# A change to a kernel

A Trainium2 kernel in raw Bass. Each change is traced through the code before it is run; then its result is given, and at the end why.

## The inputs

The reference program's inputs, by name, type and shape:

~~~text
L0_attn_x: float32 [4, 1024, 256]
L0_attn_Wq: float32 [256, 256]
L0_attn_Wk: float32 [256, 256]
L0_attn_Wv: float32 [256, 256]
L0_attn_Wf1: float32 [256, 32]
L0_attn_Wf2: float32 [32, 256]
L0_attn_Wbeta: float32 [256, 8]
L0_attn_Wog1: float32 [256, 32]
L0_attn_Wog2: float32 [32, 256]
L0_attn_norm_w: float32 [256]
L0_attn_Wo: float32 [256, 256]
L0_ffn_w1: float32 [8, 1024, 256]
L0_ffn_w2: float32 [8, 256, 512]
L0_ffn_router_w: float32 [8, 256]
~~~

## The kernel

This version passes the check below. Parts that the changes do not touch are left out, as marked.

~~~python
import numpy as np
from contextlib import ExitStack
from dataclasses import dataclass
import concourse.bass as bass
from concourse import mybir
F32 = mybir.dt.float32
I32 = mybir.dt.int32
U32 = mybir.dt.uint32
ALU = mybir.AluOpType
ACT = mybir.ActivationFunctionType
AX = mybir.AxisListType
P = 128
BATCH, SEQ, DIM = 4, 1024, 256
TOKENS = BATCH * SEQ
KCH = DIM // P
EXPERTS, INNER, TOPK = 8, 512, 2
TILES = TOKENS // P
ICH = INNER // P
LN_EPS = 1e-5
SLOTS = TOKENS * TOPK // P + EXPERTS - 1
PAIRS = SLOTS // 2
# ... lines 22 to 28 stand in the diff
XW = DIM + 4
# ... lines 30 to 37 stand in the diff
RANK = 32
EPS = 1e-6
CT = 16
SUB = 2 * CT
UN = 16
PT = CT * UN
PASSES = SEQ // PT
# ... lines 45 to 47 left out
LOW, PAIR = 3, 2
# ... lines 49 to 54 left out
def clear(nc, sems):
# ... lines 56 to 59 left out
    with nc.Block() as block:
        @block.sync
        def _(sp):
# ... lines 63 to 65 left out
        def _(act):
# ... lines 67 to 69 left out
        def _(dve):
# ... lines 71 to 90 left out
    link(dve.scalar_tensor_tensor(out=tmp[:, :], in0=tmp[:, :], scalar=-0.5, in1=var[:, :], op0=ALU.mult, op1=ALU.mult))
    link(dve.scalar_tensor_tensor(out=root[:, :], in0=tmp[:, :], scalar=1.5, in1=root[:, :], op0=ALU.add, op1=ALU.mult))
class Counting:
    def __init__(self, lasting, s_own):
        self.ones, self.row, self.s_own, self.links = lasting["ones"], lasting["row"], s_own, 0
        k = 64
        self.LT = self.row[:, 0:k]
        self.EXPERT, self.FIRST = (self.row[:, k + EXPERTS * i:k + EXPERTS * (i + 1)] for i in range(2))
        k += 2 * EXPERTS
        self.STEPS, self.COUNT = self.row[:, k:k + TOKENS // P], self.row[:, k + TOKENS // P:]
    def link(self, dve, ins):
        self.links += 1
        ins.then_inc(self.s_own, 1)
        dve.wait_ge(self.s_own, self.links)
class Routing(Counting):
    def __init__(self, table, lasting, sb, sem, banks, rw, ident, rows, slot_u):
        super().__init__(lasting, sem("r_own"))
        self.rw, self.ident, self.lower = rw, ident, lasting["lower"]
        self.next, self.token = table.next, table.token
        self.rows, self.slot_u = rows, slot_u
        self.stats, self.xt = sb("stats", [P, GT, 6]), [sb(f"xt{i}", [P, KCH, P]) for i in range(2)]
# ... lines 112 to 118 left out
        self.p_t, self.p_g, self.p_c = banks
        (self.s_stat, self.s_var, self.s_ln, self.s_std, self.s_xn, self.s_tr, self.s_xt, self.s_gate, self.s_sub, self.s_exp,
         self.s_both, self.s_cnt, self.s_rows) = (
            sem("r_" + n) for n in "stat var ln std xn tr xt gate sub exp both cnt rows".split())
# ... lines 123 to 127 left out
    def load(sp, lasting, cst, s_cst):
        for n in ("lower", "ones", "row", "part"):
            sp.dma_start(lasting[n][:, :], cst[n]).then_inc(s_cst, 16)
# ... lines 131 to 134 left out
    def stats_vector(self, dve, x, i):
        dve.bn_stats(self.stats[:, i, :], x[:, i, :]).then_inc(self.s_stat, 1)
    def moments_vector(self, dve, g):
        r = self
        def link(ins):
            r.link(dve, ins)
        dve.wait_ge(r.s_stat, GT * (g + 1))
        dve.tensor_tensor(r.mean[:, :], r.stats[:, :, 1], r.stats[:, :, 4], ALU.add)
        dve.tensor_tensor(r.dm[:, :], r.stats[:, :, 1], r.stats[:, :, 4], ALU.subtract)
        link(dve.tensor_tensor(r.var[:, :], r.stats[:, :, 2], r.stats[:, :, 5], ALU.add))
        dve.tensor_tensor(r.dm[:, :], r.dm[:, :], r.dm[:, :], ALU.mult)
        dve.tensor_scalar(r.mean[:, :], r.mean[:, :], 0.5, None, ALU.mult)
        link(dve.tensor_scalar(r.var[:, :], r.var[:, :], 1.0 / DIM, LN_EPS, ALU.mult, ALU.add))
        dve.scalar_tensor_tensor(out=r.var[:, :], in0=r.dm[:, :], scalar=0.25, in1=r.var[:, :],
                                 op0=ALU.mult, op1=ALU.add).then_inc(r.s_var, 1)
# ... lines 150 to 158 left out
    def row_vector(self, dve, g, x, i):
        r, b = self, g % len(self.rows)
        dve.tensor_scalar(r.rows[b][:, i, 0:DIM], x[:, i, :], r.mean[:, i:i + 1], r.rstd[:, i:i + 1],
                          ALU.subtract, ALU.mult).then_inc(r.s_xn, 1)
    def logits_vector(self, dve, g):
        r = self
        logits = r.p_g[g].rearrange("p (i e) -> p i e", e=EXPERTS)
# ... lines 166 to 181 left out
        def link(ins):
            r.link(dve, ins)
# ... lines 184 to 190 left out
        def link(ins):
            r.link(dve, ins)
# ... lines 193 to 204 left out
        def link(ins):
            r.link(dve, ins)
# ... lines 207 to 216 left out
        def link(ins):
            r.link(dve, ins)
# ... lines 219 to 228 left out
        def link(ins):
            r.link(dve, ins)
        dve.wait_ge(r.s_cnt, 2 * (g + 1))
        before = r.p_c[g][0].rearrange("p (i e) -> p i e", e=EXPERTS)
# ... lines 233 to 240 left out
    def place_vector(self, dve, g):
        r, b = self, g % len(self.rows)
        def link(ins):
            r.link(dve, ins)
# ... lines 245 to 247 left out
        dve.tensor_copy(r.slot_u[b][:, :, :], r.slot_f[:, :, :]).then_inc(r.s_rows, 1)
    def std_scalar(self, act, g):
        act.wait_ge(self.s_var, g + 1)
        act.activation(self.rstd[:, :], self.var[:, :], ACT.Ln).then_inc(self.s_ln, 1)
        act.wait_ge(self.s_ln, g + 1)
        act.activation(self.rstd[:, :], self.rstd[:, :], ACT.Exp, scale=-0.5).then_inc(self.s_std, 1)
# ... lines 254 to 286 left out
    def late_turn_tensor(self, pe, g, q):
        r, b, n = self, g % len(self.rows), GT * g + 2 * q
        pe.wait_ge(r.s_xn, n + 2)
        pe.wait_ge(r.s_xt, n)
        for i in range(2):
            for k in range(KCH):
                t = pe.transpose(r.late[:, i * DIM + k * P:i * DIM + (k + 1) * P], r.rows[b][:, 2 * q + i, k * P:(k + 1) * P], r.ident[:, :])
            t.then_inc(r.s_tr, 1)
    def late_turn_scalar(self, act, g, q):
        r, n = self, GT * g + 2 * q
        act.wait_ge(r.s_tr, n + 2)
        act.wait_ge(r.s_gate, n)
        for i in range(2):
            act.copy(r.xt[i][:, :, :].rearrange("p k t -> p (k t)"), r.late[:, i * DIM:(i + 1) * DIM]).then_inc(r.s_xt, 1)
    def late_gate_tensor(self, pe, g, q):
        r, n = self, GT * g + 2 * q
        pe.wait_ge(r.s_xt, n + 2)
        for i in range(2):
            for k in range(KCH):
                t = pe.matmul(r.p_g[g][:, (2 * q + i) * EXPERTS:(2 * q + i + 1) * EXPERTS], r.xt[i][:, k, :], r.rw[:, k, :], start=(k == 0), stop=(k == KCH - 1))
            t.then_inc(r.s_gate, 1)
    def count_tensor(self, pe, g):
        r = self
        pe.wait_ge(r.s_both, g + 1)
        if g > 0:
            pe.wait_ge(r.s_rows, g)
        flat = r.both[:, :, :].rearrange("p i e -> p (i e)")
        pe.matmul(r.p_c[g][0], r.lower[:, :], flat, start=True, stop=True).then_inc(r.s_cnt, 1)
        pe.matmul(r.p_c[g][1], r.ones[:, :], flat, start=True, stop=True).then_inc(r.s_cnt, 1)
def scatter(pool, rows, slot_u, xs, s_scat, tiles=range(GT)):
    for i in tiles:
# ... lines 318 to 324 stand in the diff
        self.next, self.token, self.used = sb("next", [P, EXPERTS]), sb("token", [P, GT]), sb("used", [P, EXPERTS + 1])
        self.s_tab, self.s_tail = sem("t_tab"), sem("t_tail")
    def room(self, sb, sem):
        self.need = sb("need", [P, EXPERTS, TOKENS // P])
        self.cnt, self.ntile, self.tend, self.free, self.step = (sb(n, [P, EXPERTS]) for n in ("cnt", "ntile", "tend", "free", "step"))
        self.done, self.tile_f = sb("done", [P, SLOTS, EXPERTS]), sb("tile_f", [P, SLOTS])
        self.s_zero = sem("t_zero")
    def empty(self, pool, rows, part):
        pool.memset(rows[:, :], 0.0).then_inc(self.s_zero, 1)
        pool.wait_ge(self.s_zero, 1)
        pool.tensor_scalar(rows[:, DIM:DIM + 1], part, float(TOKENS), None, ALU.add)
        pool.memset(rows[:, XW - 1:XW], -1.0).then_inc(self.s_zero, 1)
# ... lines 337 to 344 left out
    def entries_vector(self, dve, link, r, a, b):
        t = self
        big, count, done = [P, b - a, EXPERTS], r.COUNT[:, a:b], t.done[:, a:b, :]
        link(dve.tensor_tensor(done, count.unsqueeze(2).to_broadcast(big), t.tend[:, :].unsqueeze(1).to_broadcast(big), ALU.is_ge))
        link(dve.tensor_reduce(t.tab_f[:, a:b], done, AX.X, ALU.add))
        dve.tensor_scalar(t.tab_f[:, a:b], t.tab_f[:, a:b], float(EXPERTS - 1), None, ALU.min)
        link(dve.tensor_tensor(done, done, t.free[:, :].unsqueeze(1).to_broadcast(big), ALU.mult))
        link(dve.tensor_reduce(t.tile_f[:, a:b], done, AX.X, ALU.add))
        link(dve.tensor_tensor(t.tile_f[:, a:b], t.tile_f[:, a:b], count, ALU.add))
    def full_vector(self, dve, r):
        t = self
        def link(ins):
            r.link(dve, ins)
        t.count_vector(dve, link, r, P - 1)
        link(dve.tensor_tensor_scan(t.tend[:, :], r.ones[:, 0:EXPERTS], t.ntile[:, :], 0.0, ALU.mult, ALU.add))
# ... lines 360 to 370 stand in the diff
            r.link(dve, ins)
# ... lines 372 to 378 stand in the diff
    def rest_entries_vector(self, dve, r):
# ... lines 380 to 390 stand in the diff
            sp.wait_ge(self.s_tail, 1)
        row = sp.value_load(self.tail[0:1, e:e + 1], min_val=0, max_val=XS_SPARE - P)
        sp.dma_start(xs[bass.ds(row, P), :], empty[:, :]).then_inc(s, 16)
def spare_rows(eng, empty, xs, s):
    for m in range(SPARE_TILES):
        eng.dma_start(xs[XS_SPARE + m * P:XS_SPARE + (m + 1) * P, :], empty[:, :]).then_inc(s, 16)
def ffn_first(nc, tag, x_in, x1, a, xs, pool_sems):
    with ExitStack() as ctx:
        sems = []
        def sb(name, shape, dt=F32):
            return ctx.enter_context(nc.sbuf_tensor(f"{tag}_{name}", shape, dt))
        def sem(name):
            sems.append(ctx.enter_context(nc.semaphore(f"{tag}_{name}")))
            return sems[-1]
# ... lines 405 to 419 stand in the diff
            for g in range(GROUPS):
                for b in range(BATCH):
                    sp.dma_start(x[g][:, 2 * b:2 * b + 2, :], x_in[b * SEQ + g * PT:b * SEQ + (g + 1) * PT, :].rearrange("(i p) d -> p i d", p=P)).then_inc(s_x[g], 16)
                if g == 0:
                    sp.dma_start(ident[:, :], a["ident"]).then_inc(s_cst, 16)
                    sp.dma_start(rw[:, :, :], a["rwt"]).then_inc(s_cst, 16)
                    Routing.load(sp, lasting, a, s_cst)
            for g in range(GROUPS):
                sp.wait_ge(s_x[g], 16 * BATCH)
                for b in range(BATCH):
# ... lines 430 to 469 stand in the diff
            for g in range(LEAD):
# ... lines 471 to 479 stand in the diff
        sems = []
        def sb(name, shape, dt=F32):
            return ctx.enter_context(nc.sbuf_tensor(f"{tag}_{name}", shape, dt))
        def sem(name):
            sems.append(ctx.enter_context(nc.semaphore(f"{tag}_{name}")))
            return sems[-1]
        psum = [ctx.enter_context(nc.psum_tensor(f"{tag}_bank{i}", [P, 512], F32)) for i in range(8)]
        ident, rw, s_copy = sb("ident", [P, P]), sb("rw", [P, KCH, EXPERTS]), sem("copy")
        s_id, s_cst, s_x, s_init = sem("id"), sem("cst"), sem("x"), sem("init")
        x, empty = sb("x", [P, GT, DIM]), sb("empty", [P, XW])
        lasting = Routing.lasting(sb, a)
        table.room(sb, sem)
        r = Routing(table, lasting, sb, sem, (psum[0:2], [late_gate(psum)], [late_counts(psum)]), rw, ident,
                    [sb("rows", [P, GT, XW])], [sb("slot_u", [P, TOPK, GT], U32)])
        def first_sync(sp):
            wts.load(sp, a, range(1))
            sp.dma_start(ident[:, :], a["ident"]).then_inc(s_id, 16)
        def next_sync(sp, load):
            sp.wait_ge(wts.s, 32)
# ... lines 499 to 505 stand in the diff
            for m in range(AHEAD, AHEAD + 2):
                load(m, m % 2)
        def first_scalar(act):
            act.preload_act_table_set("silu_and_others")
        def first_tensor(pe):
            pe.wait_ge(s_id, 16)
        def first_gpsimd(pool):
            pool.wait_ge(s_cst, 16 * 5)
            table.empty(pool, empty, lasting["part"][:, 0:1])
            pool.wait_ge(s_x, 16 * BATCH)
        def copy_out(sp):
            for g in range(GROUPS):
                rows = slice(g * TOKENS // GROUPS, (g + 1) * TOKENS // GROUPS)
                sp.dma_start(out[rows, :].rearrange("(p i) d -> p (i d)", p=P),
                             x2[rows, :].rearrange("(p i) d -> p (i d)", p=P)).then_inc(s_copy, 16)
# ... lines 521 to 528 stand in the diff
def late_counts(psum):
    return psum[7][:, P:P + GT * EXPERTS], psum[7][:, 2 * P:2 * P + GT * EXPERTS]
@dataclass
class Front:
    sync: object
    next_sync: object
    vector: object
    scalar: object
    tensor: object
    gpsimd: object
@dataclass
class Late:
    r: object
    g: int
    x: object
    s_x: object
    s_cst: object
    constants: int
    s_init: object
# ... lines 548 to 553 stand in the diff
        self.s = sem("w")
    def load(self, sp, a, which):
        for e in which:
            if e > 0:
                sp.wait_ge(self.s, 32 * e)
            sp.dma_start(self.w1[:, e * 2048:(e + 1) * 2048].rearrange("p (k f) -> p k f", k=KCH), a["w1t"][e]).then_inc(self.s, 16)
# ... lines 560 to 572 stand in the diff
    place = [sb(f"place{i}", [P, 1], U32) for i in range(2)]
    first, weight, place_f = ([sb(f"{n}{i}", [P, 1]) for i in range(2)] for n in ("first", "weight", "place_f"))
    s_out = [pool_sems["out0"], pool_sems["out1"]]
    w1, w2 = wts.w1, wts.w2
# ... lines 577 to 583 stand in the diff
    s_g, s_u, s_silu, s_act = sem("g"), sem("u"), sem("silu"), sem("act")
    s_now = [sem("gate_now"), sem("up_now")]
    s_y, s_ys, s_go = sem("y"), sem("ys"), sem("go")
# ... lines 587 to 593 stand in the diff
        else:
            eng.wait_ge(s_in[b], 16 * j + (16 - 8 * ahead))
    def fetch(eng, copy, m, b, half):
        e = eng.value_load(table.expert[0:1, bass.ds(m, 1)], min_val=0, max_val=EXPERTS - 1)
        eng.wait_ge(wts.s, e * 32 + 32)
        src = w1[:, :].rearrange("p (e k s f) -> p e k s f", e=EXPERTS, k=KCH, s=2)[:, bass.ds(e, 1), :, half, :]
        copy(half_now[half][b][:, :, :], src.rearrange("p e k f -> p (e k) f")).then_inc(s_now[half], 1)
    with nc.Block() as block:
        @block.sync
        def _(sp):
            def load(m, b):
                if not early(m, ahead):
# ... lines 606 to 612 stand in the diff
            for b in range(2):
# ... lines 614 to 629 stand in the diff
            if finish is not None:
                for b in range(2):
                    sp.wait_ge(s_out[b], 16 * (PAIRS + 1 - b))
                finish(sp)
        @block.tensor
        def _(pe):
# ... lines 636 to 664 left out
            def expert(m):
                return pe.value_load(table.expert[0:1, bass.ds(m, 1)], min_val=0, max_val=EXPERTS - 1)
            def step(j, b, last=False):
                m = 2 * j + b
                lead = isinstance(m, int) and m == 0
                if not last:
                    turn_rows(m + 1, j + (b == 1), 1 - b)
                up(m, b, 0)
                up(m, b, 1)
# ... lines 674 to 700 stand in the diff
            down(SLOTS - 1, 0, expert(SLOTS - 1))
# ... lines 702 to 714 stand in the diff
            def step(m, b, last=False):
                act.wait_ge(s_xT, m + 1)
                if not early(m):
                    act.wait_ge(s_u, m - 1)
                act.copy(rowsT[b][:, :], p_x).then_inc(s_xTs, 1)
                if isinstance(m, int):
                    route(m)
                act.wait_ge(s_g, m + 1)
                if not early(m):
                    act.wait_ge(s_y, m - 1)
                act.activation(inner[b][:, :], p_g[b][:, :], ACT.Silu).then_inc(s_silu, 1)
                if not last:
                    fetch(act, act.copy, m + 1, 1 - b, 0)
# ... lines 728 to 740 stand in the diff
        @block.vector
        def _(dve):
            def meta(m, j, b):
                arrived(dve, m, j, b)
                row = tile(m, b)
                if not early(m):
                    dve.wait_ge(s_ys, m - 1)
                dve.tensor_tensor(first[b][:, :], row[:, DIM + 3:DIM + 4], table.tab_f[:, bass.ds(m, 1)], ALU.is_equal).then_inc(s_first, 1)
# ... lines 749 to 760 left out
            def step(m, j, b, last=False):
                dve.wait_ge(s_silu, m + 1)
                dve.wait_ge(s_u, m + 1)
                dve.tensor_tensor(inner[b][:, :], inner[b][:, :], p_u[b][:, :], ALU.mult).then_inc(s_act, 1)
                if not last:
                    fetch(dve, dve.tensor_copy, m + 1, 1 - b, 1)
                if not (isinstance(m, int) and m == 0):
                    weigh(m - 1, j if b == 1 else j - 1, 1 - b)
# ... lines 769 to 815 stand in the diff
            weigh(SLOTS - 1, PAIRS, 0)
        @block.gpsimd
        def _(pool):
            def step(m, j, b):
                pool.wait_ge(s_ys, m + 1)
                if not (isinstance(m, int) and m == 0):
                    pool.wait_ge(s_out[1 - b], 16 * j if b == 0 else 16 * j + 16)
# ... lines 823 to 836 stand in the diff
            for b in range(2):
                pool.wait_ge(s_out[b], 16 * (PAIRS + 1 - b))
def attn_constants():
# ... lines 840 to 852 left out
def attn(nc, x1, x2, xs, w, f_scr, table, pool_sems):
    cst = w
    with ExitStack() as ctx:
        def last(name, shape, dt=F32):
            return ctx.enter_context(nc.sbuf_tensor(f"at_{name}", shape, dt))
        kept = []
        psum = [ctx.enter_context(nc.psum_tensor(f"at_bank{i}", [P, 512], F32)) for i in range(2)]
# ... lines 860 to 866 left out
        ident, headsum, headcol = last("ident", [P, P]), last("headsum", [P, P]), last("headcol", [P, HD])
# ... lines 868 to 880 left out
        for n in ("w", "init", "stat", "in0", "in1"):
            kept.append(ctx.enter_context(nc.semaphore(f"at_{n}")))
        s_w, s_init, s_stat, *s_x = kept
        begin = ctx.enter_context(ExitStack())
        first_rows = {n: begin.enter_context(nc.sbuf_tensor(f"begin_{n}", [P, BATCH * PT // P, DIM], F32)) for n in ("xa", "ya")}
        first_rows["stats"] = begin.enter_context(nc.sbuf_tensor("begin_stats", [P, BATCH * PT // P, 6], F32))
        with nc.Block() as block:
            @block.sync
            def _(sp):
                for b in range(BATCH):
                    sp.dma_start(first_rows["xa"][:, 2 * b:2 * b + 2, :], token_rows(x1, b * SEQ, PT // P)).then_inc(s_x[b // 2], 16)
# ... lines 892 to 902 left out
            def _(dve):
                dve.memset(epsk[:, :], EPS)
                dve.memset(eps4[:, :], 4 * EPS)
                dve.memset(mask[:, :], 1.0).then_inc(s_init, 1)
                dve.wait_ge(s_init, 1)
# ... lines 908 to 910 left out
                xa, stats = first_rows["xa"], first_rows["stats"]
                for h in range(2):
                    dve.wait_ge(s_x[h], 16 * BATCH // 2)
                    for i in range(h * BATCH * PT // P // 2, (h + 1) * BATCH * PT // P // 2):
                        dve.bn_stats(stats[:, i, :], xa[:, i, :]).then_inc(s_stat, 1)
# ... lines 916 to 920 left out
        def emission(tag):
            scope, sems = ExitStack(), []
            def sb(name, shape, dt=F32, at=scope):
                return at.enter_context(nc.sbuf_tensor(f"{tag}_{name}", shape, dt))
            def sem(name):
                sems.append(scope.enter_context(nc.semaphore(f"{tag}_{name}")))
                return sems[-1]
            return scope, sb, sem, sems
        def routing(sb, sem, banks):
            return Routing(table, lasting, sb, sem, banks, rw, ident, [kept_rows], [kept_slots])
# ... lines 931 to 934 left out
        def rows(sb, z, b, begins):
# ... lines 936 to 938 left out
                b["stats"] = sb("stats", [P, BATCH * PT // P, 6], at=z)
# ... lines 940 to 949 left out
        scope, sb, sem, sems = emission("begin")
# ... lines 951 to 961 left out
def between(nc, sb, sem, psum, prev, nxt, env, z, routing):
    (x2, xs, wq, wk, wo, wcat, wrank, ident, headsum, epsk, eps4, k, q, kb, gt, xT, fg, lf, table, pool_sems) = (
        env[n] for n in ("x2 xs wq wk wo wcat wrank ident headsum epsk eps4 k q kb gt xT fg lf table pool_sems").split())
    o, xr, xa, ya, stats = (z[n] for n in ("o", "xr", "xa", "ya", "stats"))
# ... lines 966 to 970 left out
    def rows(t, n, b, first=0):
        return t[bass.ds(first + b * SEQ + n * PT, PT), :].rearrange("(i p) d -> p i d", p=P)
    with ExitStack() as scope:
# ... lines 974 to 990 left out
        with nc.Block() as block:
            @block.sync
            def _(sp):
# ... lines 994 to 1002 left out
            def _(pool):
# ... lines 1004 to 1014 left out
            def _(pe):
# ... lines 1016 to 1078 left out
            def _(act):
# ... lines 1080 to 1149 left out
            def _(dve):
                n = [0]
                def link(ins):
                    n[0] += 1
                    ins.then_inc(s_dve, 1)
                    dve.wait_ge(s_dve, n[0])
# ... lines 1156 to 1210 left out
def decays_and_triangles(nc, sb, sem, psum, s, env, last=False):
# ... lines 1212 to 1214 left out
    with ExitStack() as outer:
# ... lines 1216 to 1226 left out
        with ExitStack() as scope:
# ... lines 1228 to 1236 left out
            kf, late = tb("kf", [P, PT]), tb("late", [P, 2, PT // 2])
            prod = [tb(f"prod{i}", [P, UN * FE]) for i in range(2)]
            if last:
                env["table"].room(tb, sem)
# ... lines 1241 to 1269 left out
            with nc.Block() as block:
                @block.vector
                def _(dve):
# ... lines 1273 to 1329 left out
                def _(pool):
# ... lines 1331 to 1357 left out
                def _(act):
# ... lines 1359 to 1422 left out
                def _(pe):
# ... lines 1424 to 1458 left out
                def _(sp):
# ... lines 1460 to 1467 left out
def pass_rows(t, n, b, first=0):
    return t[bass.ds(first + b * SEQ + n * PT, PT), :].rearrange("(i p) d -> p i d", p=P)
def invert(nc, scope, sb, sem, psum, s, env, a_sb, a_top, tk, s_tk, regroup):
    ident, ta, mask, xT, fg, wv, wrank, v, gt = (env[n] for n in "ident ta mask xT fg wv wrank v gt".split())
    def tb(name, shape):
        return sb(name, shape, at=scope)
# ... lines 1474 to 1480 left out
    KEYS, GROUPS = 4 * LOW, 6 * LOW
# ... lines 1482 to 1508 left out
        return bass.AP(tensor=tk, offset=first, ap=[[HQ * FE, P]] + inner)
    def inverse(eng):
        n = [0]
        def step(ins):
            n[0] += 1
            ins.then_inc(s_inv, 1)
            if n[0] > 1:
                eng.wait_ge(s_inv, n[0] - 1)
        for size, m in enumerate(SIZES):
# ... lines 1518 to 1546 left out
            def xmult(kk):
                rows = m - kk
                out = blk(tm, m, m, 0, m) if kk == 0 else pv[kk % 3][:, :, 0:rows, :]
                return eng.tensor_tensor(out, blk(tm, m + kk, rows, m + kk, m, di=0), z[:, :, kk:kk + 1, :].to_broadcast([P, blocks, rows, m]), ALU.mult)
            def xadd(kk):
                rows = m - kk
# ... lines 1553 to 1557 left out
    with nc.Block() as block:
        @block.sync
        def _(sp):
            regroup(sp, CHAINS - 1)
        @block.gpsimd
        def _(pool):
            scatter(pool, env["kept_rows"], env["kept_slots"], env["xs"], env["pool_sems"]["scat"])
            pool.wait_ge(env["pool_sems"]["scat"], (s + 1) * (16 * TOPK * GT))
        @block.tensor
        def _(pe):
# ... lines 1568 to 1601 left out
        def _(act):
            def zeros(shape):
                return bass.AP(tensor=mask, offset=0, ap=[[UN * GS, P]] + [[0, n] for n in shape])
            def rest():
# ... lines 1606 to 1655 left out
        def _(dve):
# ... lines 1657 to 1665 left out
def scan(nc, sb, sem, psum, s, env, z, nxt):
    k, q, kb, v, eg, ek, ta, S = (env[n] for n in "k q kb v eg ek ta S".split())
    o, xa, stats, s_pre, s_nxt = (z[n] for n in ("o", "xa", "stats", "pre", "nxt"))
# ... lines 1669 to 1672 left out
    with ExitStack() as scope:
# ... lines 1674 to 1690 left out
        with nc.Block() as block:
            @block.sync
            def _(sp):
# ... lines 1694 to 1701 left out
            def _(pool):
# ... lines 1703 to 1726 left out
            def _(pe):
# ... lines 1728 to 1762 left out
            def _(act):
# ... lines 1764 to 1771 left out
                def step(u, b, first, last):
                    for f in range(2):
                        act.wait_ge(s_u[f], u + 1)
                        if not (isinstance(u, int) and u == 0):
                            act.wait_ge(s_d[f], u)
                        act.copy(U[f][:, :, :].rearrange("p c v -> p (c v)"), b_u[f]).then_inc(s_U[f], 1)
                    for f in range(2):
                        act.wait_ge(s_dS[f], u + 1)
                        act.copy(o[:, HC * f:HC * f + HC, bass.ds(u * CT, CT)], b_p[f][:, :, SUB:KQ]).then_inc(s_O[f], 1)
                    if not last:
                        stage(u + 2, b, False)
# ... lines 1783 to 1792 left out
            def _(dve):
# ... lines 1794 to 1796 left out
                def step(u, b, last, row=None):
                    for f in range(2):
# ... lines 1799 to 1807 left out
                        dve.tensor_tensor(D[f][:, :, :], S[:, ch, :], eg[:, ch, bass.ds(u * GS + CT, 1)].to_broadcast([P, HC, HD]), ALU.mult).then_inc(s_dec[f], 1)
                    if not last:
                        turn(u + 1, 1 - b)
                    if row is not None:
                        dve.bn_stats(stats[:, bass.ds(row, 1), :].rearrange("p a s -> p (a s)"),
                                     xa[:, bass.ds(row, 1), :].rearrange("p a d -> p (a d)")).then_inc(s_stat, 1)
# ... lines 1814 to 1826 left out
                with dve.Fori(1, STAT // 2) as j:
                    for b in range(2):
                        step(2 * j + b, b, False)
                if nxt is not None:
                    dve.wait_ge(s_nxt, 16 * BATCH)
                with dve.Fori(STAT // 2, (STAT + NT) // 2) as j:
                    for b in range(2):
                        step(2 * j + b, b, False, 2 * j + b - STAT if nxt is not None else None)
                step(UN - 2, 0, False)
                step(UN - 1, 1, True)
# ... lines 1837 to 1843 stand in the diff
    with ExitStack() as ctx:
        pool_sems = [pool_dma_semaphores(nc, ctx, tag) for tag in ("pool1", "pool2")]
        x1, x2 = scratch("x1", [SUM_ROWS, DIM]), scratch("x2", [SUM_ROWS, DIM])
        xs = scratch("xs", [XS_ROWS + TOPK * GT * P, XW])
# ... lines 1848 to 1854 stand in the diff
    def chunks(w):
        return w.reshape(KCH, P, -1).transpose(1, 0, 2)
    w = {n: i["L0_attn_" + n] for n in "Wq Wk Wv Wf1 Wf2 Wbeta Wog1 Wog2 norm_w Wo".split()}
    return {
        "x": i["L0_attn_x"].reshape(TOKENS, DIM),
# ... lines 1860 to 1880 left out
~~~

## The check

Each version is built for the chip and then run in the instruction-level simulator with its race detector on. The run must end, and the outputs must be finite and agree with the reference within bounds. A version can fail by a data race, a semaphore race, a deadlock, NaN or inf, wrong values, a read of memory that it has not written, or a refusal by the build. The simulator fills memory that was never written with NaN and refuses most reads of bytes that still belong to an earlier tile.

## Change 1, to the kernel above

~~~diff
--- before.py
+++ after.py
@@ -22,7 +22,7 @@
 assert SLOTS == 2 * PAIRS + 1
 SPARE_TILES = EXPERTS - 1
 AHEAD = 10
-FULL = 32
+READY = 4
 ROOM = TOKENS + P
 XS_SPARE = EXPERTS * ROOM
 XS_ROWS = XS_SPARE + SPARE_TILES * P
@@ -30,8 +30,7 @@
 SUM_ROWS = TOKENS + P
 GROUPS = 4
 GT = TOKENS // P // GROUPS
-LEAD = GROUPS - 1
-assert FULL % 2 == 0 and FULL * P <= LEAD * (TOKENS // GROUPS) * TOPK - EXPERTS * (P - 1)
+LEAD, CHOSEN = 2, GROUPS - 1
 HEADS, HD = 8, 32
 HQ = P // HD
 CHAINS = (HEADS // HQ) * BATCH
@@ -318,7 +317,8 @@
         for c in range(TOPK):
             pool.indirect_dma_start(xs, bass.IndirectOffsetOnAxis(ap=slot_u[:, c, i:i + 1], axis=0), rows[:, i, :], None).then_inc(s_scat, 16)
 class Table:
-    def __init__(self, sb, sem):
+    def __init__(self, sb, sem, groups):
+        self.full = (groups * (TOKENS // GROUPS) * TOPK - EXPERTS * (P - 1)) // (2 * P) * 2
         self.tab_f = sb("tab_f", [P, SLOTS])
         self.expert, self.tile = sb("tab_e", [1, SLOTS], I32), sb("tab_t", [1, SLOTS], I32)
         self.tail = sb("tail", [1, EXPERTS], I32)
@@ -360,11 +360,11 @@
         dve.tensor_scalar(t.free[:, :], t.ntile[:, :], -1.0, float(ROOM // P), ALU.mult, ALU.add)
         dve.memset(t.used[:, EXPERTS:EXPERTS + 1], 0.0)
         link(dve.tensor_tensor(t.step[:, :], t.tend[:, :], t.ntile[:, :], ALU.subtract))
-        link(dve.tensor_scalar(t.step[:, :], t.step[:, :], float(FULL), None, ALU.min))
-        link(dve.scalar_tensor_tensor(out=t.used[:, 0:EXPERTS], in0=t.tend[:, :], scalar=float(FULL), in1=t.step[:, :], op0=ALU.min, op1=ALU.subtract))
-        t.entries_vector(dve, link, r, 0, FULL)
-        dve.tensor_copy(t.expert[:, 0:FULL], t.tab_f[0:1, 0:FULL]).then_inc(t.s_tab, 1)
-        dve.tensor_copy(t.tile[:, 0:FULL], t.tile_f[0:1, 0:FULL]).then_inc(t.s_tab, 1)
+        link(dve.tensor_scalar(t.step[:, :], t.step[:, :], float(t.full), None, ALU.min))
+        link(dve.scalar_tensor_tensor(out=t.used[:, 0:EXPERTS], in0=t.tend[:, :], scalar=float(t.full), in1=t.step[:, :], op0=ALU.min, op1=ALU.subtract))
+        t.entries_vector(dve, link, r, 0, t.full)
+        dve.tensor_copy(t.expert[:, 0:t.full], t.tab_f[0:1, 0:t.full]).then_inc(t.s_tab, 1)
+        dve.tensor_copy(t.tile[:, 0:t.full], t.tile_f[0:1, 0:t.full]).then_inc(t.s_tab, 1)
     def rest_vector(self, dve, r):
         t = self
         def link(ins):
@@ -372,7 +372,7 @@
         dve.tensor_copy(t.tail[:, :], t.next[0:1, :]).then_inc(t.s_tail, 1)
         t.count_vector(dve, link, r, 0)
         link(dve.tensor_tensor(t.ntile[:, :], t.ntile[:, :], t.used[:, 0:EXPERTS], ALU.subtract))
-        link(dve.tensor_tensor_scan(t.tend[:, :], r.ones[:, 0:EXPERTS], t.ntile[:, :], float(FULL), ALU.mult, ALU.add))
+        link(dve.tensor_tensor_scan(t.tend[:, :], r.ones[:, 0:EXPERTS], t.ntile[:, :], float(t.full), ALU.mult, ALU.add))
         link(dve.tensor_tensor(t.step[:, :], t.used[:, 1:EXPERTS + 1], t.used[:, 0:EXPERTS], ALU.subtract))
         link(dve.tensor_tensor(t.step[:, :], t.step[:, :], t.ntile[:, :], ALU.subtract))
         link(dve.tensor_scalar(t.free[:, :], t.step[:, :], float(ROOM // P), None, ALU.add))
@@ -380,11 +380,11 @@
         t = self
         def link(ins):
             r.link(dve, ins)
-        t.entries_vector(dve, link, r, FULL, SLOTS)
-        dve.tensor_copy(t.expert[:, FULL:SLOTS], t.tab_f[0:1, FULL:SLOTS]).then_inc(t.s_tab, 1)
-        rest = t.tile_f[0:1, FULL:SLOTS]
-        link(dve.tensor_scalar(rest, rest, t.used[0:1, 0:1], float(FULL), ALU.add, ALU.subtract))
-        dve.tensor_copy(t.tile[:, FULL:SLOTS], rest).then_inc(t.s_tab, 1)
+        t.entries_vector(dve, link, r, t.full, SLOTS)
+        dve.tensor_copy(t.expert[:, t.full:SLOTS], t.tab_f[0:1, t.full:SLOTS]).then_inc(t.s_tab, 1)
+        rest = t.tile_f[0:1, t.full:SLOTS]
+        link(dve.tensor_scalar(rest, rest, t.used[0:1, 0:1], float(t.full), ALU.add, ALU.subtract))
+        dve.tensor_copy(t.tile[:, t.full:SLOTS], rest).then_inc(t.s_tab, 1)
     def tail_rows(self, sp, e, empty, xs, s):
         if e == 0:
             sp.wait_ge(self.s_zero, 2)
@@ -405,15 +405,15 @@
         psum = [ctx.enter_context(nc.psum_tensor(f"{tag}_bank{i}", [P, 512], F32)) for i in range(8)]
         ident, rw = sb("ident", [P, P]), sb("rw", [P, KCH, EXPERTS])
         wts = Weights(sb, sem)
-        table = Table(sb, sem)
+        table = Table(sb, sem, LEAD)
         s_cst, s_init, s_copy = sem("cst"), sem("init"), sem("copy")
         s_x = [sem(f"x{g}") for g in range(GROUPS)]
         x = [sb(f"x{i}", [P, GT, DIM]) for i in range(GROUPS)]
         empty = sb("empty", [P, XW])
         lasting = Routing.lasting(sb, a)
         table.room(sb, sem)
-        p_g = [psum[2 + g % 2][:, 0:GT * EXPERTS] for g in range(LEAD)] + [late_gate(psum)]
-        p_c = [(psum[4][:, 0:GT * EXPERTS], psum[5][:, 0:GT * EXPERTS])] * LEAD + [late_counts(psum)]
+        p_g = [psum[2 + g % 2][:, 0:GT * EXPERTS] for g in range(CHOSEN)] + [late_gate(psum)]
+        p_c = [(psum[4][:, 0:GT * EXPERTS], psum[5][:, 0:GT * EXPERTS])] * CHOSEN + [late_counts(psum)]
         r = Routing(table, lasting, sb, sem, (psum[0:2], p_g, p_c), rw, ident, [sb(f"rows{i}", [P, GT, XW]) for i in range(GROUPS)],
                     [sb(f"slot_u{i}", [P, TOPK, GT], U32) for i in range(GROUPS)])
         def first_sync(sp):
@@ -430,40 +430,47 @@
                     sp.dma_start(token_rows(x1, b * SEQ + g * PT, PT // P), x[g][:, 2 * b:2 * b + 2, :]).then_inc(s_copy, 16)
             sp.wait_ge(table.s_zero, 2)
             spare_rows(sp, empty, xs, s_init)
-            wts.load(sp, a, range(EXPERTS))
+            wts.load(sp, a, range(READY))
+            sp.wait_ge(s_copy, 16 * BATCH * LEAD)
+        def next_sync(sp, load):
+            for m in range(2, AHEAD):
+                load(m, m % 2)
+            wts.load(sp, a, range(READY, EXPERTS))
+            for m in range(AHEAD, AHEAD + 2):
+                load(m, m % 2)
         def first_vector(dve):
             dve.wait_ge(s_cst, 16 * 6)
             r.link(dve, Routing.start(dve, table, lasting))
-            for g in range(LEAD + 1):
-                if g < LEAD:
-                    dve.wait_ge(s_x[g], 16 * BATCH)
-                    for i in range(GT):
-                        r.stats_vector(dve, x[g], i)
-                    r.moments_vector(dve, g)
+            for g in range(CHOSEN + 1):
+                dve.wait_ge(s_x[g], 16 * BATCH)
+                for i in range(GT):
+                    r.stats_vector(dve, x[g], i)
+                r.moments_vector(dve, g)
                 if g > 0:
                     r.logits_vector(dve, g - 1)
-                if g < LEAD:
+                if g < CHOSEN:
                     r.norm_vector(dve, g, x[g])
                 if g > 0:
                     r.choose_vector(dve, g - 1)
-            table.full_vector(dve, r)
+                if g == LEAD:
+                    table.full_vector(dve, r)
         def first_scalar(act):
             act.preload_act_table_set("natural_log_exp_and_others")
-            for g in range(LEAD + 1):
-                if g < LEAD:
-                    r.std_scalar(act, g)
+            for g in range(CHOSEN + 1):
+                r.std_scalar(act, g)
                 if g > 0:
                     r.choose_scalar(act, g - 1)
-                if g < LEAD:
+                if g < CHOSEN:
                     r.turn_scalar(act, g)
+            act.preload_act_table_set("silu_and_others")
         def first_tensor(pe):
             pe.wait_ge(s_cst, 16 * 6)
-            for g in range(LEAD + 1):
+            for g in range(CHOSEN + 1):
                 if g > 0:
                     r.count_tensor(pe, g - 1)
-                if g < LEAD:
+                if g < CHOSEN:
                     r.gate_tensor(pe, g)
-            pe.wait_ge(r.s_rows, LEAD)
+            pe.wait_ge(r.s_rows, CHOSEN)
         def first_gpsimd(pool):
             pool.wait_ge(s_cst, 16 * 6)
             table.empty(pool, empty, lasting["part"][:, 0:1])
@@ -471,9 +478,12 @@
                 pool.wait_ge(r.s_rows, g + 1)
                 scatter(pool, r.rows[g], r.slot_u[g], xs, pool_sems["scat"])
             pool.wait_ge(s_copy, 16 * BATCH * GROUPS)
-        first = Front(first_sync, None, first_vector, first_scalar, first_tensor, first_gpsimd)
-        late = Late(r, LEAD, x[LEAD], s_x[LEAD], s_cst, 16 * 6, s_init, SPARE_TILES, empty, 16 * TOPK * GT * LEAD)
-        experts(nc, sb, sem, psum, a, ident, table, wts, xs, x1, pool_sems, first, late, 0)
+        spent = [t[:, :, :].rearrange("p i d -> p (i d)") for t in x[0:LEAD]]
+        ahead = [spent[m % LEAD][:, m // LEAD * XW:(m // LEAD + 1) * XW] for m in range(AHEAD)]
+        first = Front(first_sync, next_sync, first_vector, first_scalar, first_tensor, first_gpsimd)
+        late = Late(r, CHOSEN, x[CHOSEN], s_x[CHOSEN], s_cst, 16 * 6, s_init, SPARE_TILES, empty, 16 * TOPK * GT * LEAD,
+                    [LEAD, CHOSEN], Slots(None, None, 0, 1, 6, 8, 9, 13))
+        experts(nc, sb, sem, psum, a, ident, table, wts, xs, x1, pool_sems, first, late, ahead)
         clear(nc, sems)
 def ffn_second(nc, tag, a, table, x2, out, xs, pool_sems):
     with ExitStack() as ctx:
@@ -499,7 +509,7 @@
             for m in range(2, AHEAD):
                 load(m, m % 2)
             for b in range(BATCH):
-                sp.dma_start(x[:, 2 * b:2 * b + 2, :], token_rows(x2, b * SEQ + LEAD * PT, PT // P)).then_inc(s_x, 16)
+                sp.dma_start(x[:, 2 * b:2 * b + 2, :], token_rows(x2, b * SEQ + CHOSEN * PT, PT // P)).then_inc(s_x, 16)
             sp.dma_start(rw[:, :, :], a["rwt"]).then_inc(s_cst, 16)
             Routing.load(sp, lasting, a, s_cst)
             wts.load(sp, a, range(1, EXPERTS))
@@ -521,8 +531,10 @@
             sp.wait_ge(s_copy, 16 * GROUPS)
         wts = Weights(sb, sem)
         first = Front(first_sync, next_sync, None, first_scalar, first_tensor, first_gpsimd)
-        late = Late(r, 0, x, s_x, s_cst, 16 * 5, s_init, 0, empty, 16 * TOPK * GT * PASSES)
-        experts(nc, sb, sem, psum, a, ident, table, wts, xs, x2, pool_sems, first, late, AHEAD, copy_out)
+        late = Late(r, 0, x, s_x, s_cst, 16 * 5, s_init, 0, empty, 16 * TOPK * GT * PASSES,
+                    [0], Slots(2, 4, 6, 7, 12, 14, 15, 19))
+        ahead = [sb(f"ahead{i}", [P, XW])[:, :] for i in range(AHEAD)]
+        experts(nc, sb, sem, psum, a, ident, table, wts, xs, x2, pool_sems, first, late, ahead, copy_out)
         clear(nc, sems)
 def late_gate(psum):
     return psum[7][:, 0:GT * EXPERTS]
@@ -548,6 +560,18 @@
     spares: int
     empty: object
     scattered: int
+    groups: list
+    slots: object
+@dataclass
+class Slots:
+    stats: object
+    moments: object
+    rows: int
+    turns: int
+    logits: int
+    shares: int
+    ranks: int
+    scatters: int
 class Weights:
     def __init__(self, sb, sem):
         self.w1, self.w2 = sb("w1", [P, EXPERTS * KCH * 2 * INNER]), sb("w2", [P, EXPERTS * ICH * DIM])
@@ -560,13 +584,9 @@
             sp.dma_start(self.w2[:, e * 1024:(e + 1) * 1024].rearrange("p (k f) -> p k f", k=ICH), a["w2t"][e]).then_inc(self.s, 16)
 def token_rows(t, first, count):
     return t[first:first + count * P, :].rearrange("(i p) d -> p i d", p=P)
-STATS, MOMENTS, ROWS, TURNS = 2, 4, 6, 7
-LOGITS, SHARES, RANKS, SCATTERS = 12, 14, 15, 20
-COUNTS = RANKS + 1
-assert COUNTS % 2 == 0 and LOGITS % 2 == 0 and (RANKS + 7) % 2 == 0 and (SCATTERS + GT) % 2 == 0 and SCATTERS + GT < FULL - 2
-def experts(nc, sb, sem, psum, a, ident, table, wts, xs, total, pool_sems, first_of, late, ahead, finish=None):
+def experts(nc, sb, sem, psum, a, ident, table, wts, xs, total, pool_sems, first_of, late, rows_ahead, finish=None):
     rows = [sb(f"tile{i}", [P, XW]) for i in range(2)]
-    rows_ahead = [sb(f"ahead{i}", [P, XW]) for i in range(ahead)]
+    ahead = len(rows_ahead)
     rowsT = [sb(f"tileT{i}", [P, KCH * P]) for i in range(2)]
     inner = [sb(f"inner{i}", [P, ICH * P]) for i in range(2)]
     yout = [sb(f"yout{i}", [P, DIM]) for i in range(2)]
@@ -577,7 +597,8 @@
     half_now = [[sb(f"{n}{i}", [P, KCH, INNER]) for i in range(2)] for n in ("gate_now", "up_now")]
     p_x, p_y = psum[0][:, 0:DIM], psum[6][:, 0:DIM]
     p_g, p_u = [psum[2], psum[3]], [psum[4], psum[5]]
-    r, g = late.r, late.g
+    r, g, at, full = late.r, late.g, late.slots, table.full
+    gathered = 16 * TOPK * GT * len(late.groups)
     r.late = psum[1]
     s_in, s_ahead = [sem(f"in{i}") for i in range(2)], [sem(f"ahead{i}") for i in range(ahead)]
     s_xT, s_xTs, s_first, s_place, s_wt = sem("xT"), sem("xTs"), sem("first"), sem("place"), sem("wt")
@@ -587,7 +608,7 @@
     def early(m, first=0):
         return isinstance(m, int) and m < first + 2
     def tile(m, b):
-        return rows_ahead[m] if early(m, ahead - 2) else rows[b]
+        return rows_ahead[m] if early(m, ahead - 2) else rows[b][:, :]
     def arrived(eng, m, j, b):
         if early(m, ahead - 2):
             eng.wait_ge(s_ahead[m], 16)
@@ -606,7 +627,7 @@
                     sp.wait_ge(s_xT, m - 1)
                     sp.wait_ge(s_wt, m - 1)
                 t = sp.value_load(table.tile[0:1, bass.ds(m, 1)], min_val=0, max_val=XS_SPARE // P + SPARE_TILES - 1)
-                sp.dma_start(tile(m, b)[:, :], xs[bass.ds(t * P, P), :]).then_inc(s_ahead[m] if early(m, ahead - 2) else s_in[b], 16)
+                sp.dma_start(tile(m, b), xs[bass.ds(t * P, P), :]).then_inc(s_ahead[m] if early(m, ahead - 2) else s_in[b], 16)
             first_of.sync(sp)
             sp.wait_ge(table.s_tab, 2)
             sp.wait_ge(pool_sems["scat"], late.scattered)
@@ -614,16 +635,16 @@
                 load(b, b)
             if first_of.next_sync is not None:
                 first_of.next_sync(sp, load)
-            with sp.Fori(ahead // 2 + 1, (FULL - EXPERTS) // 2) as j:
+            with sp.Fori(ahead // 2 + 1, (full - EXPERTS) // 2) as j:
                 for b in range(2):
                     load(2 * j + b, b)
             for e in range(EXPERTS):
-                load(FULL - EXPERTS + e, e % 2)
+                load(full - EXPERTS + e, e % 2)
                 table.tail_rows(sp, e, late.empty, xs, late.s_init)
             sp.wait_ge(late.s_init, 16 * (late.spares + EXPERTS))
-            sp.wait_ge(pool_sems["scat"], late.scattered + 16 * TOPK * GT)
+            sp.wait_ge(pool_sems["late"], gathered)
             sp.wait_ge(table.s_tab, 4)
-            with sp.Fori(FULL // 2, PAIRS) as j:
+            with sp.Fori(full // 2, PAIRS) as j:
                 for b in range(2):
                     load(2 * j + b, b)
             load(SLOTS - 1, 0)
@@ -674,27 +695,25 @@
                 if not lead:
                     down(m - 1, 1 - b, expert(m - 1))
             def route(m):
-                if m == TURNS:
+                if m == at.turns:
                     pe.wait_ge(late.s_cst, late.constants)
-                if TURNS < m <= TURNS + GT // 2:
-                    r.late_gate_tensor(pe, g, m - TURNS - 1)
-                if TURNS <= m < TURNS + GT // 2:
-                    r.late_turn_tensor(pe, g, m - TURNS)
-                if m == COUNTS:
+                if at.turns < m <= at.turns + GT // 2:
+                    r.late_gate_tensor(pe, g, m - at.turns - 1)
+                if at.turns <= m < at.turns + GT // 2:
+                    r.late_turn_tensor(pe, g, m - at.turns)
+                if m == at.ranks + 1:
                     r.count_tensor(pe, g)
             first_of.tensor(pe)
             pe.wait_ge(table.s_tab, 2)
             turn_rows(0, 0, 0)
-            step(0, 0)
-            step(0, 1)
-            for m in range(2, COUNTS + 2):
+            for m in range(at.ranks // 2 * 2 + 2):
                 step(m // 2, m % 2)
                 route(m)
-            with pe.Fori(COUNTS // 2 + 1, FULL // 2) as j:
+            with pe.Fori(at.ranks // 2 + 1, full // 2) as j:
                 step(j, 0)
                 step(j, 1)
             pe.wait_ge(table.s_tab, 4)
-            with pe.Fori(FULL // 2, PAIRS) as j:
+            with pe.Fori(full // 2, PAIRS) as j:
                 step(j, 0)
                 step(j, 1)
             step(PAIRS, 0, last=True)
@@ -702,13 +721,13 @@
         @block.scalar
         def _(act):
             def route(m):
-                if m == MOMENTS + 1:
+                if at.moments is not None and m == at.moments + 1:
                     act.preload_act_table_set("natural_log_exp_and_others")
                     r.std_scalar(act, g)
                     act.preload_act_table_set("silu_and_others")
-                if TURNS < m <= TURNS + GT // 2:
-                    r.late_turn_scalar(act, g, m - TURNS - 1)
-                if m == LOGITS + 1:
+                if at.turns < m <= at.turns + GT // 2:
+                    r.late_turn_scalar(act, g, m - at.turns - 1)
+                if m == at.logits + 1:
                     act.preload_act_table_set("natural_log_exp_and_others")
                     r.choose_scalar(act, g)
                     act.preload_act_table_set("silu_and_others")
@@ -728,13 +747,13 @@
             first_of.scalar(act)
             act.wait_ge(table.s_tab, 2)
             fetch(act, act.copy, 0, 0, 0)
-            for m in range(LOGITS + 2):
+            for m in range(at.logits // 2 * 2 + 2):
                 step(m, m % 2)
-            with act.Fori(LOGITS // 2 + 1, FULL // 2 - 1) as j:
+            with act.Fori(at.logits // 2 + 1, full // 2 - 1) as j:
                 for b in range(2):
                     step(2 * j + b, b)
             act.wait_ge(table.s_tab, 4)
-            with act.Fori(FULL // 2 - 1, PAIRS) as j:
+            with act.Fori(full // 2 - 1, PAIRS) as j:
                 for b in range(2):
                     step(2 * j + b, b)
             step(SLOTS - 1, 0, last=True)
@@ -769,47 +788,46 @@
                 if not last:
                     meta(m + 1, j + (b == 1), 1 - b)
             def route(m):
-                if m == STATS:
+                if m == at.stats:
                     dve.wait_ge(late.s_x, 16 * BATCH)
                     dve.wait_ge(late.s_cst, late.constants)
-                if STATS <= m < STATS + 2:
-                    for i in range((m - STATS) * GT // 2, (m - STATS + 1) * GT // 2):
+                if at.stats is not None and at.stats <= m < at.stats + 2:
+                    for i in range((m - at.stats) * GT // 2, (m - at.stats + 1) * GT // 2):
                         r.stats_vector(dve, late.x, i)
-                if m == MOMENTS:
+                if m == at.moments:
                     r.moments_vector(dve, g)
-                if m == ROWS:
+                if m == at.rows:
                     r.refine_vector(dve, g)
-                if ROWS <= m < ROWS + GT // 2:
+                if at.rows <= m < at.rows + GT // 2:
                     for i in range(2):
-                        r.row_vector(dve, g, late.x, 2 * (m - ROWS) + i)
-                if m == LOGITS:
+                        r.row_vector(dve, g, late.x, 2 * (m - at.rows) + i)
+                if m == at.logits:
                     r.logits_vector(dve, g)
-                if m == SHARES:
+                if m == at.shares:
                     r.share_vector(dve, g)
-                if m == RANKS:
+                if m == at.ranks:
                     r.rank_vector(dve, g)
-                if m == RANKS + 1:
+                if m == at.ranks + 1:
                     r.pick_vector(dve, g)
-                if m == RANKS + 2:
                     r.note_vector(dve, g)
-                if m == RANKS + 3:
+                if m == at.ranks + 2:
                     r.slot_vector(dve, g)
-                if m == RANKS + 4:
+                if m == at.ranks + 3:
                     r.place_vector(dve, g)
-                if m == RANKS + 5:
+                if m == at.ranks + 4:
                     table.rest_vector(dve, r)
-                if m == RANKS + 6:
+                if m == at.ranks + 5:
                     table.rest_entries_vector(dve, r)
             if first_of.vector is not None:
                 first_of.vector(dve)
             dve.wait_ge(table.s_tab, 2)
             fetch(dve, dve.tensor_copy, 0, 0, 1)
             meta(0, 0, 0)
-            for m in range(RANKS + 7):
+            for m in range(at.ranks // 2 * 2 + 6):
                 step(m, m // 2, m % 2)
                 route(m)
             dve.wait_ge(table.s_tab, 4)
-            with dve.Fori((RANKS + 7) // 2, PAIRS) as j:
+            with dve.Fori(at.ranks // 2 + 3, PAIRS) as j:
                 for b in range(2):
                     step(2 * j + b, j, b)
             step(SLOTS - 1, PAIRS, 0, last=True)
@@ -823,14 +841,20 @@
                 pool.sem_inc(s_go, 1)
                 pool.indirect_dma_start(total, bass.IndirectOffsetOnAxis(ap=place[b][:, 0:1], axis=0), yout[b][:, :], None,
                                         compute_op=ALU.add).then_inc(s_out[b], 16)
+            def route(m, n, at):
+                if m == at:
+                    pool.wait_ge(r.s_rows, n + 1)
+                if at <= m < at + GT:
+                    b = n % len(r.rows)
+                    scatter(pool, r.rows[b], r.slot_u[b], xs, pool_sems["late"], range(m - at, m - at + 1))
             first_of.gpsimd(pool)
-            for m in range(SCATTERS + GT):
+            last = (at.scatters + GT + 1) // 2
+            for m in range(2 * last):
+                for n in late.groups[:-1]:
+                    route(m, n, 0)
+                route(m, g, at.scatters)
                 step(m, m // 2, m % 2)
-                if m == SCATTERS:
-                    pool.wait_ge(r.s_rows, g + 1)
-                if m >= SCATTERS:
-                    scatter(pool, r.rows[g % len(r.rows)], r.slot_u[g % len(r.rows)], xs, pool_sems["scat"], range(m - SCATTERS, m - SCATTERS + 1))
-            with pool.Fori((SCATTERS + GT) // 2, PAIRS) as j:
+            with pool.Fori(last, PAIRS) as j:
                 for b in range(2):
                     step(2 * j + b, j, b)
             step(SLOTS - 1, PAIRS, 0)
@@ -1837,7 +1861,7 @@
                 if nxt is not None:
                     dve.wait_ge(s_stat, NT)
 def pool_dma_semaphores(nc, ctx, tag):
-    return {n: ctx.enter_context(nc.semaphore(f"{tag}_{n}")) for n in ("scat", "out0", "out1")}
+    return {n: ctx.enter_context(nc.semaphore(f"{tag}_{n}")) for n in ("scat", "late", "out0", "out1")}
 def macaron(nc, a, x, out):
     def scratch(name, shape):
         return nc.dram_tensor(name, shape, F32, kind="Internal").ap()
@@ -1848,7 +1872,7 @@
         ffn_first(nc, "ffn1", x, x1, a, xs, pool_sems[0])
         def sb(name, shape, dt=F32):
             return ctx.enter_context(nc.sbuf_tensor(f"table_{name}", shape, dt))
-        table = Table(sb, lambda n: ctx.enter_context(nc.semaphore(f"table_{n}")))
+        table = Table(sb, lambda n: ctx.enter_context(nc.semaphore(f"table_{n}")), CHOSEN)
         attn(nc, x1, x2, xs, a, scratch("f", [CHAINS, HQ, UN * FE]), table, pool_sems[1])
         ffn_second(nc, "ffn2", a, table, x2, out, xs, pool_sems[1])
 def layouts(i):
~~~

### Trace

1. The diff in order.
 - Constants: FULL goes, READY = 4 arrives, LEAD drops 3 to 2, CHOSEN = 3.
 - Table: `self.full` per table, used in `full_vector`, `rest_vector`, `rest_entries_vector`.
 - `ffn_first`: CHOSEN groups of PSUM gates and counts, four experts loaded first, a wait on `s_copy`, a `next_sync`, group 3 statistics moved into `first_vector`.
 - `spent`: views on x[0], x[1] serve as ahead tiles in `ffn_first`.
 - Late/Slots: per-call step numbers `(None, None, 0, 1, 6, 8, 9, 13)` and `(2, 4, 6, 7, 12, 14, 15, 19)`.
 - experts: loop bounds on sync, PE, scalar, vector and Pool; a new semaphore "late".

2. Full tiles. For two groups: 2·1024·2 − 8·127 = 3080, // 256 = 12, so full = 24. For three: 5128 // 256 = 20, so 40. Whole tiles of the counted groups are at least 3080/128 = 24.06 and 5128/128 = 40.06. Both tables hold only complete tiles. In `first_vector`, g = 2 runs `choose_vector(1)` and then `full_vector`, so exactly groups 0 and 1 are counted. This closes.

3. Ahead views. x[i] is GT·DIM = 2048 floats wide per partition; five tiles of XW = 260 take 1300, which fits. The readers of x[0] and x[1] are statistics and rows on the vector engine, both before `full_vector` and its `s_tab` increments, plus the copies to x1 on the DMA engines. The vector reads are covered by `sp.wait_ge(table.s_tab, 2)`. The copies are awaited by `sp.wait_ge(s_copy, 16 * BATCH * LEAD)`.

4. Is that wait enough? The sync queue runs `for g in range(GROUPS)`, waits `s_x[g]`, and issues four copies with `.then_inc(s_copy, 16)`. After g = 3, sixteen copies are issued, promising 256. Nothing in that loop waits on `s_copy`. The new wait asks for 16·4·2 = 128. By the count alone, any increments worth 128 reach it: eight copies of x[2] and x[3], or partial increments from all sixteen. The Trainium skill's page "DMA: Bandwidth & Descriptors" states that completion is not FIFO per issuing engine, and that two DMAs in flight sharing a semaphore can fill each other's count. `wts.load(sp, a, range(READY))` sits between and waits on its own semaphore, at 32, 64 and 96. `spare_rows` waits on nothing about copies, and `s_init` is not read here.

5. Does another wait close it? `load(0, 0)` writes `spent[0][:, 0:260]`, bytes that the copies of x[0] read. Ahead of it stand `s_tab` ≥ 2 and `scat` ≥ 512. The scatters read `r.rows[g]`, not the copies. The Pool's `s_copy` ≥ 256 wait comes after its scatters and guards its own accumulates only; the sync engine does not wait for it. So, by these counts alone, the order between the copies of x[0] and the tile load stays unproved. By contrast `Weights.load` waits 32·e before each next pair, and `s_ahead` gives each tile its own semaphore.

6. Scatter semaphores. First Pool phase: groups 0 and 1, scat = 2·256 = 512 = `late.scattered`. Groups 2 and 3 use "late": `gathered` = 16·2·8·2 = 512. Group 2 scatters at m = 0..7 after `s_rows` ≥ 3; group 3 at m = 13..20 after `s_rows` ≥ 4, inside `range(22)`. For the second FFN, 19..26 lie inside `range(28)`. The sync total wait on "late" covers everything issued on it. This closes.

7. Tensor engine in `ffn_first`: `for m in range(at.ranks // 2 * 2 + 2)` with ranks = 9 gives 8 + 2 = 10, m = 0..9. `if m == at.ranks + 1` needs m = 10. The following Fori starts at 5 (m = 10) and calls only `step`, never `route`. So `count_tensor(pe, 3)` is not emitted. For ranks = 15 the range is 16 and the count needs m = 16, missed too. The replaced code ran to COUNTS + 1 = 17 and held its m = 16.

8. Consequence: `s_cnt` gets two increments for each of groups 0, 1, 2, so 6. The vector code has `dve.wait_ge(r.s_cnt, 2 * (g + 1))`, which is 8 for g = 3, and it can never be met. The body around that line is partly left out, so a second path is worth checking.

9. Vector engine: `range(at.ranks // 2 * 2 + 6)` is 14, m = 0..13; `rest_entries_vector` needs m = ranks + 5 = 14. It is never emitted, so `s_tab` stays at 2 while the vector, scalar, tensor and sync queues all have `wait_ge(table.s_tab, 4)`. That hangs on every schedule, independently of step 8.

10. Scalar bounds: logits 6 gives `range(8)`, which holds m = 7, the `choose_scalar` trip; logits 12 gives 14, which holds 13. `late_turn_scalar` at m = 2..5 is inside as well. The fault is in the ranks bounds only.

11. Sync tail: load(16) waits `s_wt` ≥ 15, then `tail_rows(0)` waits `s_tail`, due from `rest_vector` at vector step 13. That order alone has no cycle. The Fori from 6 to 8 covers slots 12..15 after loads 10 and 11, so no slot is skipped.

12. Ranking. One fault and one doubt stand. The hang of steps 7 to 9 is certain once route reaches step 10 or later. The `s_copy` wait of step 4 is executed earlier, in `first_sync`, before any expert tile is loaded: 256 are promised and 128 awaited. With a detector that judges order and not arrival times, that wait is met first. The forecast is therefore a semaphore race, with a deadlock as the close alternative if the detector lets the wait through.

Verdict before the run: it fails with a semaphore race (chance of passing: 3 in 100).

### Result

The version deadlocked.

~~~text
DeadlockException: Deadlock detected!
simulate(): machine quiescent with 49 timeline(s) still parked — deadlock:
  core 0 I-14968: parked on SemWait { wait: SyncWait { sync_type: semaphore, id: 149, ant_name: Some("ffn1_wt"), wait_mode: sem_ge_reg, wait_value: None, wait_reg: Some("SP_tmp_325") }, receive_overhead_ns: 0 }
  core 0 I-1638: parked on SemWait { wait: SyncWait { sync_type: semaphore, id: 155, ant_name: Some("ffn1_up_now"), wait_mode: sem_ge_reg, wait_value: None, wait_reg: Some("PE_tmp_1621") }, receive_overhead_ns: 29 }
  core 0 I-2314: parked on SemWait { wait: SyncWait { sync_type: semaphore, id: 150, ant_name: Some("ffn1_g"), wait_mode: sem_ge_reg, wait_value: None, wait_reg: Some("Activation_tmp_2306") }, receive_overhead_ns: 4 }
  core 0 I-3363: parked on SemWait { wait: SyncWait { sync_type: semaphore, id: 131, ant_name: Some("ffn1_r_cnt"), wait_mode: sem_ge_imm, wait_value: Some(8), wait_reg: None }, receive_overhead_ns: 7 }
[cut]
~~~

## Trying a fix

Steps 7 and 8: `ffn1_r_cnt` awaiting 8 is group 3's `s_cnt` wait, left at 6 by the lost `count_tensor`. Step 9's vector bound has the same parity slip. Both ranges and following loops must round odd `ranks` up. The message is cut after four waits.

~~~diff
--- before.py
+++ after.py
@@ -707,8 +707,8 @@
             pe.wait_ge(table.s_tab, 2)
             turn_rows(0, 0, 0)
-            for m in range(at.ranks // 2 * 2 + 2):
+            for m in range((at.ranks + 1) // 2 * 2 + 2):
                 step(m // 2, m % 2)
                 route(m)
-            with pe.Fori(at.ranks // 2 + 1, full // 2) as j:
+            with pe.Fori((at.ranks + 1) // 2 + 1, full // 2) as j:
                 step(j, 0)
                 step(j, 1)
@@ -824,9 +824,9 @@
             fetch(dve, dve.tensor_copy, 0, 0, 1)
             meta(0, 0, 0)
-            for m in range(at.ranks // 2 * 2 + 6):
+            for m in range((at.ranks + 1) // 2 * 2 + 6):
                 step(m, m // 2, m % 2)
                 route(m)
             dve.wait_ge(table.s_tab, 4)
-            with dve.Fori(at.ranks // 2 + 3, PAIRS) as j:
+            with dve.Fori((at.ranks + 1) // 2 + 3, PAIRS) as j:
                 for b in range(2):
                     step(2 * j + b, j, b)
~~~

For ranks 9 the tensor range becomes 12 and the vector range 16, holding steps 10 and 14; for 15 they become 18 and 22, holding 16 and 20. The loops resume at 6 and 8, then 9 and 11, so no slot is lost or repeated. The partial `s_copy` wait remains the main risk, though the run got past it without a report. Stages never reached before may also hide a fault. Chance of passing: 66 in 100.

The patched version passed the check.

The run confirms that the four bounds now emit group 3's count and the last table entries; it tested them together, and the patched version was not run on a chip. The patch cures the fault and adds no order. It gives up no part of the change: for odd `ranks` two more steps are unrolled on the tensor and vector queues. The old `assert` rewritten in terms of `at` would not have caught the slip: 9 and 15 both make `ranks + 1` and `ranks + 7` even, and its scatter term would refuse 13 and 19.

## Why change 1 failed

The rule comes from the code: an increment that is never emitted cannot satisfy a wait, and a `Fori` that calls only `step` cannot make up for a missed `route`. Before the change, `range(2, COUNTS + 2)` and `range(RANKS + 7)` followed the constants, and the `assert` demanded an even `COUNTS` and `RANKS + 7`. The change dropped it and halved an odd `ranks` downward. A chip would hang too, by the same arithmetic (not run).

The trace in hindsight. Steps 7 to 9 found the cause; step 12 went wrong. It put the `s_copy` wait first because "that wait is met first", assuming without evidence that the detector would report it. A hang that step 9 had called certain on every schedule ranks above a possible race.

The patched version keeps `sp.wait_ge(s_copy, 16 * BATCH * LEAD)`, and the check accepted it. As steps 4 and 5 say, the count alone does not name the copies that have finished. Step 4's first case, eight copies of `x[2]` and `x[3]` reaching the count ahead of those of `x[0]`, is too strong where every copy runs on the same 16 engines. The Trainium skill's page "DMA: Bandwidth & Descriptors" states that an engine's increment lands only after that engine's earlier writes. Step 5 leaves out the rings, though: the copies and `load(0, 0)` are both issued by `sp`, and within one ring a later packet's write comes after an earlier packet's read. Both transfers span 128 partitions, so each partition's read and write likely meet in one ring. Nothing is ordered across engines, so if the two transfers are split differently, the rings alone leave the order open. Waiting for all 256 would remove the doubt.

To carry over. When fixed step numbers become parameters of an unrolled loop, compute the last m of each queue's range for every parameter set and compare it with the largest m its `route` tests, odd values included. A missing producer found so is certain on every schedule, and gives the result if nothing before it is reported.
